# A change to a kernel

A Trainium2 kernel in Tile. Each change is traced through the code before it is run; then its result is given, and at the end why.

## The inputs

From the reference program:

~~~python
kernel_name = 'mk_gnn_preln_d2_gnn_r16_5e939a'
~~~

The reference program's inputs, by name, type and shape:

~~~text
x: float32 [6250, 256]
src: int32 [106250]
dst: int32 [106250]
edge_type_8: int32 [106250]
L0_gnn_W_rel: float32 [3, 8, 256, 256]
L0_gnn_W_root: float32 [3, 256, 256]
L0_gnn_bias: float32 [3, 256]
L1_gnn_Wv: float32 [256, 256]
L1_gnn_bv: float32 [256]
L1_gnn_wq: float32 [256]
L1_gnn_bq: float32 []
L1_gnn_wk: float32 [256]
L1_gnn_bk: float32 []
~~~

## The kernel

This version passes the check below. Parts that the changes do not touch are left out, as marked.

~~~python
import math
from contextlib import ExitStack
import concourse.bass as bass
import concourse.tile as tile
from concourse import mybir
from concourse.bass import ds
from concourse.masks import make_identity
from concourse._compat import with_exitstack
F32 = mybir.dt.float32
BF16 = mybir.dt.bfloat16
I32 = mybir.dt.int32
AF = mybir.ActivationFunctionType
ALU = mybir.AluOpType
AX = mybir.AxisListType
PSUM = bass.MemoryType.PSUM
DRAM = bass.MemoryType.DRAM
P = 128
KS = 19
NO_NODE = 1 << 20
MASKED = -1.0e30
FLOOR = -1.0e29
# ... lines 22 to 28 stand in the diff
GE = 4336
GK = 32
GP = 4
BUDGET = 8.5
STEP = 135
LEAD = 4
WIDE = 191
BITS = 6
OWN = 1024
MOVES = ((1 << BITS) - 1) * 8
def rows_bcast(src: bass.AP, n: int) -> bass.AP:
    return bass.AP(tensor=src.tensor, offset=src.offset, ap=[[0, P], [1, n]])
def nodes_before(e: int, mean: float) -> tuple[int, int]:
    wander = SPREAD * math.sqrt(mean - 1.0) / mean**1.5 * math.sqrt(e)
    return (max(math.floor(e / mean - wander - 1.5), 0) if e else 0,
            math.ceil(e / mean + wander + 1.5) if e else 0)
def general_path(
# ... lines 46 to 61 left out
    spare: bass.AP,
    spare_rows: bass.AP,
):
    nc = tc.nc
    N, D = x.shape
    E = src.shape[0]
    L, R = w_rel.shape[0], w_rel.shape[1]
    KH = D // P
    NT = -(-N // P)
    BP = -(-E // (P * KS))
    EP = BP * KS
    NB = P * BP
    HX = D + 1
    groups = [list(range(g, min(g + 4, NT))) for g in range(0, NT, 4)]
    def rows(t: int) -> int:
        return min(P, N - t * P)
    consts = ctx.enter_context(tc.tile_pool(name="consts", bufs=1))
    dram = ctx.enter_context(tc.tile_pool(name="dram", bufs=1, space=DRAM))
    accp = ctx.enter_context(tc.tile_pool(name="accp", bufs=1))
# ... lines 81 to 87 left out
    etab = dram.tile([NB + P, 3 * KS], I32)
    xr = dram.tile([N, R * D], F32)
    hx = dram.tile([N, HX], F32)
    xr_rows = xr.rearrange("n (r e) -> (n r) e", e=D)
    first0 = consts.tile([1, NT], I32)
    first = consts.tile([1, NT], I32)
    span_i = consts.tile([1, 1], I32)
    with tc.tile_pool(name="prep", bufs=1) as prep, \
            tc.tile_pool(name="prep_ps", bufs=1, space=PSUM) as prep_ps:
        def load_edges(name: str, a: bass.AP, fill: int):
            s = prep.tile([P, EP], I32, name=name)
            nc.vector.memset(s, fill)
            full, rest = divmod(E, EP)
# ... lines 101 to 112 left out
        et = prep.tile([P, BP, 3, KS], I32)
        nc.vector.scalar_tensor_tensor(et[:, :, 0, :], src_s, float(R), typ_s,
                                       op0=ALU.mult, op1=ALU.add)
# ... lines 116 to 119 left out
        pad = prep.tile([P, 3 * KS], I32)
# ... lines 121 to 129 left out
        up = prep.tile([P, BP], F32)
        down = prep.tile([P, BP], F32)
        for t_, base, step, n, mult in ((begins, 0, P, NT, 0), (ends, P, P, NT, 0),
                                        (up, 1, 1, BP, BP), (down, NB, -1, BP, -BP)):
# ... lines 134 to 136 left out
        over_t = lambda a: a.unsqueeze(1).to_broadcast(shape)
        over_b = lambda a: a.unsqueeze(2).to_broadcast(shape)
# ... lines 139 to 144 left out
        nc.vector.tensor_tensor(key, has, over_t(up), ALU.mult)
# ... lines 146 to 154 left out
        nc.tensor.transpose(r_ps, k_max.to_broadcast([P, P]), ident)
        lo_r = prep.tile([1, NT], F32)
        nc.vector.tensor_scalar(lo_r, r_ps[0:1, NT:2 * NT], -1.0, float(NB),
                                op0=ALU.mult, op1=ALU.add)
# ... lines 159 to 162 left out
    span = nc.values_load(span_i, min_val=0, max_val=NB)
    acc = accp.tile([P, NT, D], F32)
    def windows(body):
        nc.vector.tensor_copy(first, first0)
        with tc.For_i(0, span, P):
            with tc.tile_pool(name="ewp", bufs=4) as ewp:
                for t in range(NT):
                    at = nc.sync.value_load(first[0:1, t:t + 1], min_val=0, max_val=NB)
                    ew = ewp.tile([P, 3 * KS], I32, name="ew")
                    nc.sync.dma_start(ew, etab[ds(at, P), :])
# ... lines 173 to 177 left out
    def gather(to: bass.AP, table: bass.AP, index: bass.AP):
        nc.gpsimd.indirect_dma_start(
            out=to, out_offset=None, in_=table,
            in_offset=bass.IndirectOffsetOnAxis(ap=index, axis=0))
    by_edge = [P, KS, P]
    nodes_b = iota_n.unsqueeze(1).to_broadcast(by_edge)
    def load_x(pool, ts: list[int]):
        xt = pool.tile([P, 4, D], F32, name="xt")
# ... lines 186 to 208 left out
    def relu_t(pool, ps_pool, a: bass.AP):
        pt = ps_pool.tile([P, KH, P], F32, name="pt", bufs=2)
# ... lines 211 to 215 left out
    with tc.tile_pool(name="weights", bufs=2) as wp:
        def load_weights(l: int):
            wr = wp.tile([P, KH, R, D], F32, name="wr")
            for k in range(KH):
                nc.sync.dma_start(
                    wr[:, k], w_rel[l, :, k * P:(k + 1) * P, :].rearrange("r p e -> p r e"))
            wo = wp.tile([P, KH, D], F32, name="wo")
            nc.sync.dma_start(wo, w_root[l].rearrange("(k p) e -> p k e", p=P))
            bb = wp.tile([P, D], F32, name="bb")
            nc.sync.dma_start(bb, rows_bcast(bias[l], D))
            return wr, wo, bb
        def transform(pool, ps_pool, t: int, ht: bass.AP, weights):
            wr, wo, bb = weights
            xs = pool.tile([P, R * D], F32, name="xs", bufs=1)
            for g in range(R // 2):
# ... lines 231 to 234 left out
                to = xs[:, 2 * g * D:(2 * g + 2) * D]
# ... lines 236 to 244 left out
        weights = load_weights(0)
        with tc.tile_pool(name="tw", bufs=2) as tw, \
                tc.tile_pool(name="tps", bufs=2, space=PSUM) as tps:
            for ts in groups:
                xt = load_x(tw, ts)
# ... lines 250 to 252 left out
        for l in range(L):
            if l + 1 < L:
                weights = load_weights(l + 1)
            with tc.tile_pool(name="sw", bufs=2) as sw, \
                    tc.tile_pool(name="sps", bufs=2, space=PSUM) as sps:
                def add_messages(t: int, ew, local):
                    msg = spare_rows[:, :KS, :]
                    for j in range(KS):
                        gather(msg[:, j, :], xr_rows, ew[:, j:j + 1])
                    hot = sw.tile(by_edge, F32, name="hot")
# ... lines 263 to 270 left out
            if l + 1 < L:
                with tc.tile_pool(name="tw", bufs=2) as tw, \
                        tc.tile_pool(name="tps", bufs=2, space=PSUM) as tps:
# ... lines 274 to 281 left out
    for to, of in ((bv_s, bv), (wq_s, wq), (wk_s, wk)):
# ... lines 283 to 285 left out
    for to, of in ((bq_s, bq), (bk_s, bk)):
# ... lines 287 to 294 left out
    with tc.tile_pool(name="hw", bufs=3) as hw, \
            tc.tile_pool(name="hps", bufs=2, space=PSUM) as hps:
        for ts in groups:
            xt = load_x(hw, ts)
# ... lines 299 to 318 left out
    with tc.tile_pool(name="aw", bufs=2) as aw, \
            tc.tile_pool(name="aps", bufs=2, space=PSUM) as aps:
# ... lines 321 to 399 left out
):
    nc = tc.nc
    N, D = x.shape
    E = src.shape[0]
    L, R = w_rel.shape[0], w_rel.shape[1]
    KH = D // P
    HX = D + 1
    NT = -(-N // P)
    NG = E // GE
    REST = E - NG * GE
    KR = -(-math.ceil(REST * (1 - N / E) + 4) // P) if REST else 0
    NC = NG * GK + KR
    PB = GP * GK
    NB = -(-NC // PB)
    NW = -(-(NC - LAST) // CW) + 1
# ... lines 415 to 417 left out
    sizes = [k for _, n, _, k in runs for _ in range(n)]
    first_c = [sum(sizes[:t]) for t in range(NW)]
    NA = -(-CW // PART)
    mean = NC * P / N
    near = [(nodes_before(P * k, mean)[0], nodes_before(P * k + P, mean)[1]) for k in range(PART)]
    far = [nodes_before(P * PART * a, mean) for a in range(NA)]
# ... lines 424 to 427 left out
    spans = {n: P if n > PART else P // 2 for n in ranges}
# ... lines 429 to 431 left out
    WMAX = R * max(b - a for a, b in near)
    WMAX_W = max(b - a for n in ranges for a, b in ranges_w[n])
# ... lines 434 to 436 left out
    keep = ctx.enter_context(tc.tile_pool(name="keep", bufs=1))
    dram = ctx.enter_context(tc.tile_pool(name="tables", bufs=1, space=DRAM))
# ... lines 439 to 445 left out
    tab = [dram.tile([N + P, 3 * D], BF16, name=f"tab{i}") for i in range(L)]
    hx = dram.tile([N + P, HX], F32, name="hx")
    xa = dram.tile([N + P, D], F32, name="xa")
    src_t = keep.tile([P, NC], I32)
    seg = keep.tile([P, NC], F32)
    seg_p = keep.tile([P, NW], F32)
# ... lines 452 to 456 left out
    base_i = keep.tile([1, NW], I32)
    part_i = keep.tile([1, NA, NW], I32)
# ... lines 459 to 469 left out
    raws = ctx.enter_context(tc.tile_pool(name="raws", bufs=1, side="right")).tile(
# ... lines 471 to 487 left out
    nw = first.enter_context(tc.tile_pool(name="nw", bufs=4))
    xts = []
    def load_x(eng):
        ts = groups[len(xts)]
        xt = nw.tile([P, 4, D], F32, name="xt", bufs=7)
# ... lines 493 to 502 left out
    def statistics(g: int):
        n = len(groups[g])
        xt = xts[g]
# ... lines 506 to 544 left out
    def high(g: int):
        n = len(groups[g])
        xt = xts[g]
# ... lines 548 to 553 left out
    def less(g: int, part: int):
        n = len(groups[g])
        xt, hml = xts[g][:, :n, :], ready[g]
# ... lines 557 to 594 left out
    with tc.tile_pool(name="prep", bufs=1) as prep, \
            tc.tile_pool(name="prep_ps", bufs=1, space=PSUM) as prep_ps, \
            tc.tile_pool(name="moves", bufs=1, space=PSUM) as mps:
        WL = WIDE + 2
        LB = NG // GP
        def load_edges(name: str, a: bass.AP, front: int, fill: int, eng):
# ... lines 601 to 603 left out
            def load(to: bass.AP, g: int, i: int, dims):
                at = a.offset + g * GE + i * STEP - LEAD
# ... lines 606 to 634 left out
        for _ in range(2):
# ... lines 636 to 638 left out
        for _ in range(5):
# ... lines 640 to 680 left out
        diag = prep.tile([PB, NB, PB], F32)
# ... lines 682 to 692 left out
        ahead = prep.tile([PB, NB, WIDE], I32)
        word = prep.tile([PB, NB, WIDE], I32)
        nxt = prep.tile([PB, NB, WIDE], I32, name="nxt")
        some = prep.tile([PB, NB, WIDE], I32, name="some")
# ... lines 697 to 703 left out
        def compact(bs: slice):
# ... lines 705 to 740 left out
            for k in range(BITS):
                m = mps.tile([PB, 4, WIDE], I32, name="m")
                s_, n1 = 1 << k, n - (1 << k)
# ... lines 744 to 758 left out
        def turned(name: str, only: int | None = None):
            for b in range(0, NB, 4) if only is None else [only]:
                pt = prep_ps.tile([P, 4 * PB], F32, name="turn", bufs=3)
# ... lines 762 to 767 left out
        def tables():
# ... lines 769 to 800 left out
            nc.vector.tensor_scalar_mul(seg_b, b_ps, float(R))
            yield 1.5
            over = prep.tile([PB, NB, P], F32, name="part", bufs=2).rearrange("p b c -> p (b c)")[:, :NC]
            for (at, l_v, n), (_, d_v, _), (_, sg_v, _), (_, st_v, _), (_, o_v, _) in zip(
                    by_window(loc), by_window(dst_t), by_window(seg), by_window(seg_t),
                    by_window(over)):
                shape = [P, at.stop - at.start, n]
                nc.vector.scalar_tensor_tensor(
                    l_v, d_v, 1.0 / R, base_b[:, at].unsqueeze(2).to_broadcast(shape),
                    op0=ALU.mult, op1=ALU.subtract)
                for k in range(0, n, PART):
                    z = min(k + PART, n)
                    nc.vector.tensor_tensor(
                        sg_v[:, :, k:z], st_v[:, :, k:z],
                        seg_b[:, k // PART, at].unsqueeze(2).to_broadcast(shape[:2] + [z - k]),
                        ALU.subtract)
                nc.vector.tensor_tensor(sg_v, sg_v, lows[n].unsqueeze(1).to_broadcast(shape),
                                        ALU.subtract)
                nc.vector.tensor_tensor(o_v, sg_v, wides[n].unsqueeze(1).to_broadcast(shape),
# ... lines 820 to 822 left out
            nc.vector.memset(seg_p[:, 0:1], -1.0)
            for at, view in in_front(dst_t):
                nc.vector.scalar_tensor_tensor(loc_p[:, at], view, 1.0 / R, base_b[:, at],
                                               op0=ALU.mult, op1=ALU.subtract)
            for at, view in in_front(seg_t):
                nc.vector.tensor_tensor(seg_p[:, at], view, seg_b[:, 0, at], ALU.subtract)
# ... lines 829 to 831 left out
            counts = viol[:PB, 20:23]
# ... lines 833 to 836 left out
            def at_most(a: bass.AP, most: float):
                v = next(vs)
# ... lines 839 to 841 left out
            def at_least(a: bass.AP, least: float):
                v = next(vs)
                v = viol[:a.shape[0], v:v + 1]
                nc.vector.tensor_reduce(v, a, AX.X if len(a.shape) == 2 else AX.XY, ALU.min)
                nc.vector.tensor_scalar(v, v, -1.0, least - 0.5, op0=ALU.mult, op1=ALU.add)
            def count_of():
                i = next(ns)
                return counts[:, i:i + 1]
            at_most(over, -1.0)
            scr = prep.tile([P, NC], F32, name="low_b")
            nc.vector.scalar_tensor_tensor(scr, seg, float(-4 * OWN), seg, op0=ALU.is_gt, op1=ALU.mult)
            at_least(scr, 0.0)
            yield 2.9
            least = prep.tile([PB, NB, WIDE + 1], F32, name="some")
# ... lines 856 to 859 left out
            nc.vector.tensor_scalar_add(counts, counts, -0.5)
            for rows_, bs in ((PB, slice(0, LB)), (NG % GP * GK + KR, slice(LB, LB + 1))):
                at_least(ahead[:rows_, bs, 0], float(OWN))
                at_most(ahead[:rows_, bs, WIDE - 1], float(OWN + (1 << BITS) - 1))
            end = GE - 1 - (GK - 1) * STEP + LEAD
            for rows_, bs in ((PB, slice(0, LB)), (NG % GP * GK, slice(LB, LB + 1))):
                if rows_:
                    t_ = prep.tile([PB, NB], F32, name="t_", bufs=2)
                    nc.vector.tensor_scalar(t_[:rows_, bs], ahead[:rows_, bs, end], -1.0,
                                            float(OWN + end - (P - 1)), op0=ALU.mult, op1=ALU.add)
# ... lines 870 to 872 left out
            if REST:
                at_most(first_d[:, LB:LB + 1], float(N - (REST - KR * P)))
            yield 1.5
            for a in range(1, NA):
                at_least(part_f[:, a, :NW - 1], float(far[a][0]))
                at_most(part_f[:, a, :NW - 1], float(far[a][1]))
            row = prep.tile([1, NW], F32)
            nc.vector.tensor_sub(row, front, base)
            at_most(row, -1.0)
            row = prep.tile([1, NW], F32)
            nc.vector.tensor_sub(row[:, :NW - 1], base[:, 1:], base[:, :NW - 1])
            at_most(row[:, :NW - 1], float(P))
            at_most(base[:, 0:1], 0.0)
            at_most(base[:, NW - 2:NW - 1], float(N - P))
            at_most(base[:, NW - 1:NW], float(N - 1))
            at_least(base[:, NW - 1:NW], float(N - spans[LAST]))
# ... lines 889 to 893 left out
            nc.tensor.transpose(bad_ps, bad.to_broadcast([P, P]), ident)
# ... lines 895 to 903 left out
            nc.vector.tensor_add(lane_w, lane, base_b[:, NW - 1:NW])
            nc.vector.tensor_copy(last_i, lane_w)
            nc.vector.tensor_scalar_min(lane_w, lane_w, float(N - 1))
            nc.vector.tensor_copy(last_c, lane_w)
            yield 0.4
        def index():
            for b in range(0, NB, 4):
# ... lines 911 to 914 left out
                for pt, cs in turned("src", b):
                    nc.vector.tensor_scalar_min(src_t[:, cs], pt, float(N - 1))
                for t in range(NW):
                    if cs.start <= first_c[t] + raw_k[t][0] < cs.stop:
                        gather_raw(raws[:, t, 0, :], t, 0)
                yield 0.4
            for name in ("at", "rel", "own"):
# ... lines 922 to 924 left out
        work = index()
        for g in range(by_act):
            pass_on(g, work, BUDGET)
        for _ in work:
            pass
    more = ctx.enter_context(tc.tile_pool(name="more", bufs=1, side="right")).tile(
        [P, MORE, 1, D], F32)
    for t in range(MORE):
        gather_raw(more[:, t, 0, :], t, 1)
    def raw_rows(t: int, j: int) -> bass.AP:
        return (more if j else raws)[:, t]
    for g in range(by_act, len(groups) + 3):
        pass_on(g, iter(()), 0.0)
    first.close()
    def ordered_path():
        cst = path.enter_context(tc.tile_pool(name="cst", bufs=1))
        cps = path.enter_context(tc.tile_pool(name="cps", bufs=1, space=PSUM))
        up = cps.tile([P, WMAX], F32)
        nc.vector.tensor_copy(up, up_s)
        k_n = cst.tile([P, NW], F32)
        loops = cst.tile([P, NW, P], BF16)
# ... lines 946 to 954 stand in the diff
            nc.vector.scalar_tensor_tensor(first, after[0:1, 0:1], 0.0, base[:, t:t + 1],
                                           op0=ALU.mult, op1=ALU.add)
            return nc.sync.value_load(first[0:1, 0:1], min_val=0,
                                      max_val=N - P if t < NW - 1 else N - 1)
# ... lines 959 to 965 stand in the diff
            one = s.enter_context(tc.tile_pool(name="ones", bufs=1))
            gps = s.enter_context(tc.tile_pool(name="gps", bufs=2, space=PSUM))
            ops = s.enter_context(tc.tile_pool(name="ops", bufs=1, space=PSUM))
            AHEAD = 5
            FROM, UPTO = 2, CW - 3
# ... lines 971 to 997 stand in the diff
                for (w, b, _, _), w_of, b_of in zip(heads, (wq, wk), (bq, bk)):
                    nc.sync.dma_start(w, rows_bcast(w_of, D))
                    nc.sync.dma_start(b, rows_bcast(b_of, 1))
            def turn_heads():
                for w, b, u, c in heads:
                    scr = rp.tile([P, D], F32, name="scr")
                    col = rp.tile([P, KH], F32, name="col")
                    diag = rp.tile([P, KH, P], F32, name="x_t", bufs=2)
                    pt = ops.tile([P, KH, P], F32, name="pt")
                    for h in range(KH):
                        nc.vector.scalar_tensor_tensor(
                            scr, wv_s[:, h, :], 1.0, w, op0=ALU.mult, op1=ALU.mult,
                            accum_out=col[:, h:h + 1])
                        nc.vector.tensor_scalar(diag[:, h, :], ident, col[:, h:h + 1], None,
                                                op0=ALU.mult)
                        nc.tensor.matmul(pt[:, h, :], ones_p, diag[:, h, :], start=(h == 0),
                                         stop=(h == KH - 1), skip_group_check=True)
                    nc.scalar.copy(u, pt.rearrange("p h f -> p (h f)"))
                    nc.vector.scalar_tensor_tensor(scr, bv_s, 1.0, w, op0=ALU.mult, op1=ALU.mult,
                                                   accum_out=c)
                    nc.vector.tensor_add(c, c, b)
            def norm_split(msg: bass.AP, xr: bass.AP):
                mv, std = moments(rp, xr, 1)
                yield
                nc.vector.reciprocal(std[:, :1], std[:, :1])
                rstd = std
                v = xr[:, 0, :]
                nc.vector.tensor_scalar(v, v, mv[:, 0, 0:1], rstd[:, 0:1], op0=ALU.subtract,
                                        op1=ALU.mult)
                nc.scalar.activation(msg[:, 0, :], v, AF.Relu)
                yield
                nc.vector.scalar_tensor_tensor(v, v, 0.0, msg[:, 0, :], op0=ALU.max,
                                               op1=ALU.subtract)
                nc.scalar.copy(msg[:, 1, :], v)
                yield
                nc.vector.tensor_sub(msg[:, 2, :], v, msg[:, 1, :])
                yield
            def count_loops(t: int):
                n = sizes[t]
                c0 = first_c[t]
                width = max(hi - lo for lo, hi in ranges_w[n])
                rel = op.tile([P, CW], F32, name="rel")
                nc.vector.tensor_sub(rel[:, :n], loc[:, c0:c0 + n], lows_n[n])
                hot = op.tile([P, CW, WMAX_W], BF16, name="hot_n")
                nc.vector.tensor_tensor(
                    hot[:, :n, :width], up[:, :width].unsqueeze(1).to_broadcast([P, n, width]),
                    rel[:, :n].unsqueeze(2).to_broadcast([P, n, width]), ALU.is_equal)
                yield
                pl = ops.tile([P, P], F32, name="pl")
                for k, (lo, hi) in enumerate(ranges_w[n]):
                    nc.tensor.matmul(pl[:, lo:hi], own[:, c0 + k:c0 + k + 1].to_broadcast([P, P]),
                                     hot[:, k, :hi - lo], start=(k == 0), stop=(k == n - 1),
                                     skip_group_check=True)
                    if k % 2:
                        yield
                nc.scalar.copy(loops[:, t, :spans[n]], pl[:, :spans[n]])
                yield
            def own_rows(t: int, xt: bass.AP, ag: bass.AP):
                m = spans[sizes[t]]
                x_t = rp.tile([P, KH, P], F32, name="x_t", bufs=2)
                pt = ops.tile([P, KH, P], F32, name="pt")
                for k in range(KH):
                    for i in range(3):
                        nc.tensor.matmul(pt[:, k, :m], xt[:m, i, k * P:(k + 1) * P],
                                         ident_b[:m, :m], start=(k == 0 and i == 0),
                                         stop=(k == KH - 1 and i == 2), skip_group_check=True)
                nc.scalar.copy(x_t[:, :, :m], pt[:, :, :m])
                if m == P:
                    nc.scalar.copy(ag[:, :, :, P:], zeros)
                yield x_t
                for r in range(R):
                    nc.vector.scalar_tensor_tensor(
                        ag[:, :, r, :m], loops[:, t, :m].unsqueeze(1).to_broadcast([P, KH, m]),
                        float(r + 1), x_t[:, :, :m], op0=ALU.is_equal, op1=ALU.mult)
                    if r % 3 == 2:
                        yield x_t
            def evacuate(bank, ag: bass.AP, at, m: int):
# ... lines 1075 to 1088 stand in the diff
                po = ops.tile([P, D], F32, name="po")
                done = 0
                for i in range(parts):
                    upto = len(todo) * (i + 1) // parts
                    for r, h in todo[done:upto]:
                        if r < R:
                            nc.tensor.matmul(po[:m], ag[:, h, r, :m], wr[:, h, r, :],
                                             start=(r == 0 and h == 0), stop=False,
                                             skip_group_check=True)
                        else:
                            nc.tensor.matmul(po[:m], x_t[:, h, :m], wo[:, h, :], start=False,
                                             stop=(h == KH - 1), skip_group_check=True)
                    done = upto
                    yield
                v = rp.tile([P, D], F32, name="v")
                nc.vector.tensor_add(v[:m], po[:m], bb[:m])
                if not last:
                    hml = rp.tile([P, 3, D], BF16, name="hml")
# ... lines 1107 to 1110 left out
                    nc.scalar.copy(hml[:m, 1, :], v[:m])
                    yield
                    nc.vector.tensor_sub(hml[:m, 2, :], v[:m], hml[:m, 1, :])
                    nc.sync.dma_start(tab[l + 1][ds(at, m), :],
                                      hml[:m].rearrange("p s d -> p (s d)"))
                    return
                x1 = rp.tile([P, 1, D], F32, name="x1")
                nc.vector.scalar_tensor_tensor(x1[:m, 0, :], v[:m], 0.0, x0[:m], op0=ALU.max,
                                               op1=ALU.add)
                mv, rstd = moments(rp, x1, 1, m)
                nc.sync.dma_start(xa[ds(at, m), :], x1[:m, 0, :])
                yield
                nc.vector.reciprocal(rstd[:m, :1], rstd[:m, :1])
                shift = rp.tile([P, 1], F32, name="shift")
                nc.vector.scalar_tensor_tensor(shift[:m], mv[:m, 0, 0:1], -1.0, rstd[:m, 0:1],
                                               op0=ALU.mult, op1=ALU.mult)
                row = rp.tile([P, HX], F32, name="row")
                nc.scalar.activation(row[:m, :D], x1[:m, 0, :], AF.Relu, bias=shift[:m],
                                     scale=rstd[:m, 0:1])
                yield
                scr = rp.tile([P, D], F32, name="scr")
                qk = rp.tile([P, 2], F32, name="qk")
                for c, (_, _, u, off) in enumerate(heads):
                    nc.vector.scalar_tensor_tensor(scr[:m], row[:m, :D], 1.0, u[:m], op0=ALU.mult,
                                                   op1=ALU.mult, accum_out=qk[:m, c:c + 1])
                    to = k_n[:m, t:t + 1] if c else row[:m, D:HX]
                    nc.vector.tensor_add(to, qk[:m, c:c + 1], off[:m])
                    if c == 0:
                        nc.sync.dma_start(hx[ds(at, m), :], row[:m])
            order = [(t, k) for t in range(NW) for k in range(sizes[t])]
            for _ in count_loops(0):
                pass
            in_hand = count_loops(1)
# ... lines 1144 to 1261 stand in the diff
            cp = s.enter_context(tc.tile_pool(name="logits", bufs=2))
            rp = s.enter_context(tc.tile_pool(name="rows2", bufs=2))
            aps = s.enter_context(tc.tile_pool(name="aps", bufs=1, space=PSUM))
            NE = CW + 2
            ahead = None
            for t in range(NW):
                n, m = sizes[t], spans[sizes[t]]
                refs = [] if ahead is None else [(ahead, loc_p[:, t:t + 1])]
                for k in range(n):
                    c = first_c[t] + k
                    msg = mp.tile([P, HX], F32, name="head")
                    gather(msg, hx, src_t[:, c:c + 1])
                    refs.append((msg, loc[:, c:c + 1]))
                ahead = refs[-1][0]
                mine = rp.tile([P, HX], F32, name="mine")
                refs.append((mine, lane))
                chunks = [list(range(g, min(g + 4, len(refs)))) for g in range(0, len(refs), 4)]
                sm = rp.tile([P, 8], F32, name="sm")
                k2 = sm[:m, 0:1]
                k1 = k_n[:m, t:t + 1]
                nc.vector.tensor_scalar_mul(k2, k1, SLOPE)
                c_t = cp.tile([P, NE * P], F32, name="c")
                tops = rp.tile([P, 4], F32, name="tops")
                for g, js in enumerate(chunks):
                    pq = aps.tile([P, 4, P], F32, name="pq", bufs=3)
                    for i, j in enumerate(js):
                        other = ep.tile([P, P], F32, name="other")
                        nc.vector.tensor_scalar(other[:, :m], up[:, :m], refs[j][1], None,
                                                op0=ALU.not_equal)
                        if j == 0:
                            at = at_base(t, other)
                            xt = rp.tile([P, D], F32, name="xt")
                            nc.sync.dma_start(xt[:m], xa[ds(at, m), :])
                            nc.vector.tensor_add(xt[:m], xt[:m], bv_s[:m])
                            nc.sync.dma_start(mine, hx[ds(at, P), :])
# ... lines 1297 to 1300 left out
                    flat = pq[:m, :len(js), :].rearrange("p j e -> p (j e)")
                    to = c_t[:m, js[0] * P:(js[-1] + 1) * P]
                    nc.scalar.activation(to, flat, AF.Identity, scale=SLOPE, bias=k2)
                    nc.vector.tensor_reduce(tops[:m, g:g + 1], flat, AX.X, ALU.max)
                    nc.vector.scalar_tensor_tensor(to, flat, k1, to, op0=ALU.add, op1=ALU.max)
# ... lines 1306 to 1308 left out
                nc.vector.tensor_scalar(m2, top, SLOPE, k2, op0=ALU.mult, op1=ALU.add)
                nc.vector.scalar_tensor_tensor(neg, top, k1, m2, op0=ALU.add, op1=ALU.max)
# ... lines 1311 to 1314 left out
                for g, js in enumerate(chunks):
                    pe = aps.tile([P, 4, P], F32, name="pe", bufs=2)
                    for i, j in enumerate(js):
# ... lines 1318 to 1320 left out
                    if g % 2:
                        nc.scalar.copy(ex[:, :len(js), :m], pe[:, :len(js), :m])
                    else:
                        nc.vector.tensor_copy(ex[:, :len(js), :m], pe[:, :len(js), :m])
                    for i, j in enumerate(js):
                        for h in range(KH):
                            nc.tensor.matmul(
                                pf[:, h, :m], refs[j][0][:, h * P:(h + 1) * P], ex[:, i, :m],
                                start=(j == 0 and h == 0),
                                stop=(j == len(refs) - 1 and h == KH - 1), skip_group_check=True)
                fs = rp.tile([P, KH, P], F32, name="fs")
                nc.scalar.copy(fs[:, :, :m], pf[:, :, :m])
# ... lines 1333 to 1338 left out
                y = rp.tile([P, D], F32, name="y")
                nc.vector.scalar_tensor_tensor(y[:m], po[:m], inv, xt[:m], op0=ALU.mult,
                                               op1=ALU.add)
                if t < NW - 1:
                    nc.sync.dma_start(out[ds(at, m), :], y[:m])
                else:
                    nc.gpsimd.indirect_dma_start(
                        out=out, out_offset=bass.IndirectOffsetOnAxis(ap=last_i[:m], axis=0),
                        in_=y[:m], in_offset=None, bounds_check=N - 1, oob_is_err=False)
    unordered = nc.values_load(bad_i, min_val=0, max_val=1)
# ... lines 1349 to 1351 left out
    with cmp.Else():
        with ExitStack() as path:
            general_path(path, tc, x, src, dst, edge_type, w_rel, w_root, bias, wv, bv, wq, bq,
                         wk, bk, out, raws[:, :, 0, :], more[:, :, 0, :])
_INS = ["x", "src", "dst", "edge_type_8", "L0_gnn_W_rel", "L0_gnn_W_root", "L0_gnn_bias",
        "L1_gnn_Wv", "L1_gnn_bv", "L1_gnn_wq", "L1_gnn_bq", "L1_gnn_wk", "L1_gnn_bk"]
def kernel(**inputs):
# ... lines 1359 to 1365 left out
    for name in _INS:
# ... lines 1367 to 1370 left out
        args.append(nc.dram_tensor(f"in_{name}_dram", a.shape, _mybir.dt.from_np(a.dtype),
# ... lines 1372 to 1378 left out
~~~

## The check

Each version is built for the chip and then run in the instruction-level simulator with its race detector on. The run must end, and the outputs must be finite and agree with the reference within bounds. A version can fail by a data race, a semaphore race, a deadlock, NaN or inf, wrong values, a read of memory that it has not written, or a refusal by the build. The simulator fills memory that was never written with NaN and refuses most reads of bytes that still belong to an earlier tile. Tile gives a tile its slot at its first write; tiles of one tag take their slots in the order in which the code first writes them, while other ready work may be reordered; a deadlock over slots is found when the kernel is built.

## Change 1, to the kernel above

~~~diff
--- before.py
+++ after.py
@@ -22,7 +22,7 @@
 EPS = 1e-5
 SLOPE = 0.2
 CW = 14
-LAST = 5
+LAST = 12
 MORE = 20
 PART = 5
 SPREAD = 4.25
@@ -946,9 +946,9 @@
         wv_s = cst.tile([P, KH, D], F32)
         bv_s = cst.tile([P, D], F32)
         bs = path.enter_context(tc.tile_pool(name="bs", bufs=3))
-        def gather(to: bass.AP, table: bass.AP, index: bass.AP):
+        def gather(to: bass.AP, table: bass.AP, index: bass.AP, upto: int = N):
             nc.gpsimd.indirect_dma_start(
-                out=to, out_offset=None, in_=table[:N, :],
+                out=to, out_offset=None, in_=table[:upto, :],
                 in_offset=bass.IndirectOffsetOnAxis(ap=index, axis=0))
         def at_base(t: int, after: bass.AP):
             first = bs.tile([1, 1], I32, name="first")
@@ -959,7 +959,7 @@
         with ExitStack() as s:
             s.enter_context(tc.manual_schedule())
             wp = s.enter_context(tc.tile_pool(name="weights", bufs=1))
-            mp = s.enter_context(tc.tile_pool(name="msgs", bufs=23))
+            mp = s.enter_context(tc.tile_pool(name="msgs", bufs=22))
             op = s.enter_context(tc.tile_pool(name="hots", bufs=2))
             ap_ = s.enter_context(tc.tile_pool(name="aggs", bufs=2))
             rp = s.enter_context(tc.tile_pool(name="rows", bufs=1))
@@ -971,27 +971,71 @@
             STEPS = UPTO + 3
             RAW = 6
             heads = []
+            W_ROWS = KH * R + KH + 1
+            spare = [raws[:, i, 0, :] for i in range((L - 1) * W_ROWS, NW)]
             for name in ("q", "k"):
-                heads.append([one.tile([P, D], F32, name=f"w{name}"),
-                              one.tile([P, 1], F32, name=f"b{name}"),
-                              one.tile([P, D], F32, name=f"u{name}"),
-                              one.tile([P, 1], F32, name=f"c{name}")])
+                heads.append([spare.pop(), one.tile([P, 1], F32, name=f"b{name}"),
+                              spare.pop(), one.tile([P, 1], F32, name=f"c{name}")])
             zeros = one.tile([P, KH, R, LANES - P], F32)
             nc.vector.memset(zeros, 0.0)
             ones_p = one.tile([P, P], F32)
             nc.vector.memset(ones_p, 1.0)
             ident_b = one.tile([P, P], BF16)
             nc.vector.tensor_copy(ident_b, ident)
+            LATE = N - P
+            EARLY = sizes[0] - 1
+            parts_e = [range(a, min(a + PART, EARLY)) for a in range(0, EARLY, PART)]
+            src_f = one.tile([P, EARLY], F32)
+            nc.vector.tensor_scalar_add(src_f, src_t[:, :EARLY], float(-LATE))
+            known = one.tile([P, EARLY], F32)
+            nc.vector.tensor_single_scalar(known, src_f, -0.5, op=ALU.is_le)
+            src_e = one.tile([P, EARLY], I32)
+            nc.vector.tensor_tensor(src_e, src_t[:, :EARLY], known, ALU.mult)
+            seg_e = one.tile([P, EARLY], F32)
+            nc.vector.scalar_tensor_tensor(seg_e, seg[:, :EARLY], 1e6, known, op0=ALU.add,
+                                           op1=ALU.mult)
+            nc.vector.tensor_scalar_add(seg_e, seg_e, -1e6)
+            late = one.tile([P, len(parts_e), P * R // 2], BF16)
+            def count_late(a: int, bank, hots):
+                ks = parts_e[a]
+                oh = op.tile([P, PART, P], BF16, name="oh", bufs=1)
+                nc.vector.tensor_tensor(
+                    oh[:, :len(ks)], up[:, :P].unsqueeze(1).to_broadcast([P, len(ks), P]),
+                    src_f[:, ks[0]:ks[-1] + 1].unsqueeze(2).to_broadcast([P, len(ks), P]),
+                    ALU.is_equal)
+                for j, k in enumerate(ks):
+                    lo, hi = ranges[sizes[0]][k]
+                    nc.tensor.matmul(bank[:, 0, R * lo:R * hi], oh[:, j, :],
+                                     hots[k][0][:, :R * (hi - lo)], start=(j == 0),
+                                     stop=(j == len(ks) - 1), skip_group_check=True)
+                nc.scalar.copy(late[:, a, :R * hi], bank[:, 0, :R * hi])
+            def add_late(a: int, bank, xl, ag: bass.AP):
+                hi = ranges[sizes[0]][parts_e[a][-1]][1]
+                for h in range(KH):
+                    for s_ in range(3):
+                        nc.tensor.matmul(bank[:, h, :R * hi], xl[:, s_, h * P:(h + 1) * P],
+                                         late[:, a, :R * hi], start=(s_ == 0), stop=(s_ == 2),
+                                         skip_group_check=True)
+                evacuate(bank, ag, None if a == 0 else part_of(0, a), hi)
+            def part_of(t: int, a: int):
+                return nc.vector.value_load(part_i[0:1, a, t:t + 1], min_val=far[a][0],
+                                            max_val=far[a][1])
             def load_weights(l: int):
-                wr = wp.tile([P, KH, R, D], F32, name="wr")
+                if l == 0:
+                    wr = wp.tile([P, KH, R, D], F32, name="wr")
+                    wo = wp.tile([P, KH, D], F32, name="wo")
+                    bb = wp.tile([P, D], F32, name="bb")
+                else:
+                    i = (l - 1) * W_ROWS
+                    wr = raws[:, i:i + KH * R, 0, :].rearrange("p (k r) d -> p k r d", k=KH)
+                    wo = raws[:, i + KH * R:i + KH * R + KH, 0, :]
+                    bb = raws[:, i + KH * R + KH, 0, :]
                 for k in range(KH):
                     nc.sync.dma_start(
                         wr[:, k], w_rel[l, :, k * P:(k + 1) * P, :].rearrange("r p e -> p r e"))
-                wo = wp.tile([P, KH, D], F32, name="wo")
                 nc.sync.dma_start(wo, w_root[l].rearrange("(k p) e -> p k e", p=P))
-                bb = wp.tile([P, D], F32, name="bb")
                 nc.sync.dma_start(bb, rows_bcast(bias[l], D))
-                return wr, wo, bb
+                weights[l] = wr, wo, bb
             def load_head():
                 nc.sync.dma_start(wv_s, wv.rearrange("(k p) e -> p k e", p=P))
                 nc.sync.dma_start(bv_s, rows_bcast(bv, D))
@@ -1075,14 +1119,14 @@
                 to = ag[:, :, :, :m] if at is None else ag[:, :, :, ds(at, m)]
                 nc.vector.tensor_tensor(
                     to, to, bank[:, :, :R * m].rearrange("p h (n r) -> p h r n", r=R), ALU.add)
-            def finish(l: int, at, x_t: bass.AP, x0, ag: bass.AP, weights, t: int):
-                wr, wo, bb = weights
+            def finish(l: int, at, x_t: bass.AP, x0, ag: bass.AP, t: int):
+                wr, wo, bb = weights[l]
                 m = spans[sizes[t]]
                 last = l + 1 == L
                 if last and x0 is None:
                     x0 = rp.tile([P, D], F32, name="x0")
                     nc.sync.dma_start(x0, x[ds(at, P), :])
-                for _ in range(FROM):
+                for _ in range(FROM if t or l == 0 else FROM + len(parts_e)):
                     yield
                 parts = UPTO - FROM
                 todo = [(r, h) for r in range(R) for h in range(KH)] + [(R, h) for h in range(KH)]
@@ -1144,118 +1188,136 @@
             next(in_hand)
             raw_m = {}
             made = []
+            weights = {}
+            hots: list[tuple[bass.AP, bass.AP | None]] = []
+            def make_hots():
+                l, i = divmod(len(hots), NC)
+                t, k = order[i]
+                n = min(2, sizes[t] - k)
+                hot_p = None
+                if k == 0 and t > 0:
+                    hot_p = op.tile([P, R], BF16, name="hot_p", bufs=3)
+                    nc.vector.tensor_scalar(hot_p, up[:, :R], seg_p[:, t:t + 1], None,
+                                            op0=ALU.is_equal)
+                if l and t == 0 and k < EARLY:
+                    n = min(n, EARLY - k)
+                    of = seg_e
+                else:
+                    of = seg
+                width = R * max(hi - lo for lo, hi in ranges[sizes[t]][k:k + n])
+                pair = op.tile([P, 2, WMAX], BF16, name="hots", bufs=5)
+                nc.vector.tensor_tensor(
+                    pair[:, :n, :width], up[:, :width].unsqueeze(1).to_broadcast([P, n, width]),
+                    of[:, i:i + n].unsqueeze(2).to_broadcast([P, n, width]), ALU.is_equal)
+                for j in range(n):
+                    hots.append((pair[:, j, :], hot_p if j == 0 else None))
+            while len(hots) < AHEAD:
+                make_hots()
+            unfinished = []
+            to_copy = []
+            own_of = {}
+            bank = part_at = ag = x0 = x_t = rows_of = counts = xl = ag_e = None
+            def load_own(l: int, t: int):
+                at = nc.sync.value_load(base_i[0:1, t:t + 1], min_val=0 if t < NW - 1 else LATE,
+                                        max_val=N - P if t < NW - 1 else N - 1)
+                xt = rp.tile([P, 3, D], BF16, name="xt", bufs=2)
+                nc.sync.dma_start(xt.rearrange("p s d -> p (s d)"), tab[l][ds(at, P), :])
+                own_of[l, t] = (at, xt)
+            def add(bank, msg, hot, lo: int, hi: int, begin: bool):
+                for h in range(KH):
+                    for s_ in range(3):
+                        nc.tensor.matmul(
+                            bank[:, h, lo:hi], msg[:, s_, h * P:(h + 1) * P],
+                            hot[:, :hi - lo], start=(begin and s_ == 0), stop=False,
+                            skip_group_check=True)
+            load_own(0, 0)
+            load_weights(0)
             for l in range(L):
-                hots: list[tuple[bass.AP, bass.AP | None]] = []
-                def make_hots():
-                    i = len(hots)
-                    t, k = order[i]
-                    n = min(2, sizes[t] - k)
-                    hot_p = None
-                    if k == 0 and t > 0:
-                        hot_p = op.tile([P, R], BF16, name="hot_p", bufs=3)
-                        nc.vector.tensor_scalar(hot_p, up[:, :R], seg_p[:, t:t + 1], None,
-                                                op0=ALU.is_equal)
-                    width = R * max(hi - lo for lo, hi in ranges[sizes[t]][k:k + n])
-                    pair = op.tile([P, 2, WMAX], BF16, name="hots", bufs=5)
-                    nc.vector.tensor_tensor(
-                        pair[:, :n, :width], up[:, :width].unsqueeze(1).to_broadcast([P, n, width]),
-                        seg[:, i:i + n].unsqueeze(2).to_broadcast([P, n, width]), ALU.is_equal)
-                    for j in range(n):
-                        hots.append((pair[:, j, :], hot_p if j == 0 else None))
-                while len(hots) < AHEAD:
-                    make_hots()
                 ahead = None
-                unfinished = []
-                to_copy = []
-                bank = part_at = ag = x0 = x_t = rows_of = counts = None
-                own_of = {}
-                def load_own(t: int):
-                    at = nc.sync.value_load(base_i[0:1, t:t + 1], min_val=0,
-                                            max_val=N - P if t < NW - 1 else N - 1)
-                    m = spans[sizes[t]]
-                    xt = rp.tile([P, 3, D], BF16, name="xt", bufs=2)
-                    nc.sync.dma_start(xt[:m].rearrange("p s d -> p (s d)"),
-                                      tab[l][ds(at, m), :])
-                    own_of[t] = (at, xt)
-                load_own(0)
-                weights = load_weights(l)
-                if l == L - 1:
-                    load_head()
                 for i, (t, k) in enumerate(order):
                     n = sizes[t]
                     final = t == NW - 1
                     lo, hi = ranges[n][k]
+                    early = l > 0 and t == 0 and k < EARLY
                     if k == 0:
-                        at, xt = own_of.pop(t)
+                        at, xt = own_of.pop((l, t))
                         ag = ap_.tile([P, KH, R, LANES], F32, name="ag")
                         rows_of = own_rows(t, xt, ag)
                         counts = in_hand
                         if l == 0 and t + 2 < NW:
                             in_hand = count_loops(t + 2)
                         if l == L - 1 and final:
-                            x0 = one.tile([P, D], F32, name="x0_last")
+                            x0 = spare.pop()
                             gather(x0, x, last_c)
+                        if l == 0 and t in (NW - 16, NW - 8):
+                            load_weights(1 if t == NW - 16 else 2)
+                        if l == L - 1 and t == 0:
+                            load_head()
                     if k % PART == 0:
                         bank = gps.tile([P, KH, P * R // 2], F32, name="bank")
-                    def add(msg, hot, lo: int, hi: int, begin: bool):
-                        for h in range(KH):
-                            for s_ in range(3):
-                                nc.tensor.matmul(
-                                    bank[:, h, lo:hi], msg[:, s_, h * P:(h + 1) * P],
-                                    hot[:, :hi - lo], start=(begin and s_ == 0), stop=False,
-                                    skip_group_check=True)
                     if l == 0 and k in raw_k[t]:
                         msg = raw_m.pop(k)
                     else:
                         msg = mp.tile([P, 3, D], BF16, name="msg")
-                        gather(msg.rearrange("p s d -> p (s d)"), tab[l], src_t[:, i:i + 1])
-                    if len(hots) < min(i + AHEAD, len(order)):
+                        to = msg.rearrange("p s d -> p (s d)")
+                        if early:
+                            gather(to, tab[l], src_e[:, i:i + 1], LATE)
+                        else:
+                            gather(to, tab[l], src_t[:, i:i + 1])
+                    if len(hots) < min(l * NC + i + AHEAD, L * NC):
                         make_hots()
-                    hot, hot_p = hots[i]
+                    hot, hot_p = hots[l * NC + i]
                     if hot_p is not None:
-                        add(ahead, hot_p, 0, R, True)
-                    add(msg, hot, R * lo, R * hi, k % PART == 0 and hot_p is None)
+                        add(bank, ahead, hot_p, 0, R, True)
+                    add(bank, msg, hot, R * lo, R * hi, k % PART == 0 and hot_p is None)
                     ahead = msg
                     for c in to_copy:
                         evacuate(*c)
                     to_copy = []
                     if k % PART == 0:
-                        part_at = None if k == 0 else nc.vector.value_load(
-                            part_i[0:1, k // PART, t:t + 1], min_val=far[k // PART][0],
-                            max_val=far[k // PART][1])
+                        part_at = None if k == 0 else part_of(t, k // PART)
                     if k % PART == PART - 1 or k == n - 1:
                         to_copy.append((bank, ag, part_at, hi))
+                    if l == 0 and t == 0:
+                        for a, ks in enumerate(parts_e):
+                            if k == ks[-1]:
+                                count_late(a, gps.tile([P, KH, P * R // 2], F32, name="bank"), hots)
+                    if l and t == 0 and k == n - 1:
+                        xl = rp.tile([P, 3, D], BF16, name="xl")
+                        nc.sync.dma_start(xl.rearrange("p s d -> p (s d)"), tab[l][LATE:N, :])
+                        ag_e = ag
+                    if l and t == 1 and 0 <= k - FROM < len(parts_e):
+                        add_late(k - FROM,
+                                 gps.tile([P, KH, P * R // 2], F32, name="bank"), xl, ag_e)
                     if l == 0:
                         for j, r in enumerate(raw_k[t]):
                             if k == max(r - RAW, 0):
                                 raw_m[r] = op.tile([P, 3, D], BF16, name="raw_m", bufs=2)
                                 made.append(norm_split(raw_m[r], raw_rows(t, j)))
                         for f in list(made):
-                            for _ in range(2 if final else 1):
-                                if next(f, "done") == "done":
-                                    made.remove(f)
-                                    break
+                            if next(f, "done") == "done":
+                                made.remove(f)
                         if k == CW - 4:
                             next(in_hand, None)
                         if k:
                             next(counts, None)
                     for _ in range(0 if k == 0 else 2 if final else 1):
                         x_t = next(rows_of, x_t)
-                    if k == CW // 2 and not final:
-                        load_own(t + 1)
-                    for _ in range(-(-STEPS // (n - 1)) if final else 1):
+                    for _ in range(2 if final or early else 1):
                         for f in list(unfinished):
                             if next(f, "done") == "done":
                                 unfinished.remove(f)
-                    if l == L - 1 and i == CW // 2:
+                    if k == CW // 2 and (not final or l + 1 < L):
+                        load_own(l + final, 0 if final else t + 1)
+                    if l == L - 1 and t == 1 and k == CW // 2:
                         turn_heads()
                     if k == n - 1:
-                        unfinished.append(finish(l, at, x_t, x0, ag, weights, t))
-                for c in to_copy:
-                    evacuate(*c)
-                for f in unfinished:
-                    for _ in f:
-                        pass
+                        unfinished.append(finish(l, at, x_t, x0, ag, t))
+            for c in to_copy:
+                evacuate(*c)
+            for f in unfinished:
+                for _ in f:
+                    pass
         with ExitStack() as s:
             mp = s.enter_context(tc.tile_pool(name="heads", bufs=48))
             ep = s.enter_context(tc.tile_pool(name="edges", bufs=6))
~~~

### Trace

**Step 1, the diff in order.**
- `LAST` goes from 5 to 12, which changes the size of the last window.
- `gather` gains `upto`, which slices the DRAM table.
- `msgs` goes from 23 to 22 buffers.
- Head vectors `w` and `u`, and `x0`, become rows of `raws` through `spare`.
- New tiles `src_f`, `known`, `src_e`, `seg_e`, `late` are added in `one`. New tags are `oh` (op, 1 buffer) and `xl` (rp).
- New `count_late` and `add_late` use tag `bank` in `gps` (2 slots).
- `load_weights` puts layers 1 and 2 into `raws`.
- `finish` reads `weights[l]` and waits `len(parts_e)` more steps for window 0 of later layers.
- The layer loop no longer drains `unfinished` between layers. `hots`, `own_of` and `to_copy` run across layers.
- `load_own` for the next layer is issued in the final window.
- `turn_heads` moves from `i == CW // 2` to `t == 1 and k == CW // 2`. It touches tags `scr`, `col`, `x_t`, `pt`.

**Step 2, early index arithmetic.** `known` is 1 where src < N-128. `src_e` is src or 0, and `seg_e` is seg or -1e6. Adding and subtracting 1e6 keeps integers exact in fp32. A late edge gathers row 0 with an all-zero hot row, so it contributes nothing. `_e` tiles are written before `make_hots` reads them.

**Step 3, the pairs in `hots`.** Tag `hots` has 5 buffers, each holding two columns. Taking `sizes[0]` as 14, `EARLY` is 13 and the parts are 0-4, 5-9, 10-12. Does `count_late` hold too many? At k=4 the list must reach 9, so pairs (0,1) to (8,9) exist: five. At k=9 it must reach 14, and pairs (4,5) to (12,13) are needed: again five. At k=12 only (10,11) to (16,17) are needed. It fits exactly.

**Step 4, `bank` slots.** At l=0, t=0, k=4 the main bank is queued in `to_copy`, and `count_late` takes the second slot, which `nc.scalar.copy(late...)` frees. The k=5 bank takes that slot, and the first is then evacuated. k=9 and k=12 repeat this. In a later layer, t=1, k=2, 3, 4 each use the second slot, with `evacuate` at once; the next bank waits only on an evacuation already issued. No cycle here.

**Step 5, accumulation in the new banks.** `start=(j == 0)` clears the whole 2 KiB bank's bits for the quadrants written, so later columns with clear bits overwrite and overlapping ones add, as the Trainium skill's PSUM page states. Each `h` in `add_late` has its own 512-column bank with `R = 8`. Copying counts to BF16 is exact for small integers.

**Step 6, the delayed `finish` of window 0.** For l>0, t=0 it yields `FROM + len(parts_e)` = 5 times. Appended at t=0, k=13, it is stepped once per k in t=1. Steps at k=0 to 4 consume the five yields. `add_late` at k=2, 3, 4 precedes the first matmul, which is at k=5. The late messages therefore reach `ag` in time.

**Step 7, layer boundary.** Early gathers read `table[:LATE]`; the final window's store starts at `at` with `min_val` LATE, so it does not block them. Window NW-2's finish advances two steps per k in the final window. `load_own` for layer l+1 comes at k=7, after that finish (11 steps to its last matmul, then its stores). `xl` reads `LATE:N` at t=0, k=13; the previous final window's finish advances two steps per `early` k, so its store has been issued.

**Step 8, `raws` as weights.** Rows 0 to W_ROWS-1 are overwritten at t = NW-16, the next W_ROWS at NW-8. Readers in window t use row t. Whether NW exceeds what this needs rests on N and E. No finding is drawn.

**Step 9, moved `turn_heads`.** It makes `diag = rp.tile([P, KH, P], F32, name="x_t", bufs=2)`, the tag `own_rows` uses for `x_t`. Who holds the two slots at l=L-1, t=1, k=7?
- `x_t` of t=0: read by `finish` through `(R, h)`, the last entries of `todo`. With `UPTO = CW - 3` = 11 and `FROM` = 2 there are 9 parts. D is two blocks (the `gps`, `ops` and `up` tiles then fill eight banks), so `todo` has 18 entries, two per part. Part 0 is at k=5, part 2 at k=7, and part 8, the one that reads `x_t`, at k=13. Live.
- `x_t` of t=1: first written when `rows_of` is first advanced, at k=1 (`range(0 if k == 0 ...)`). It is read by `own_rows` afterwards and by `finish` for t=1 during t=2. Live.

So `diag` is a third tile on two slots.

**Step 10, can the wait be met?** `diag` is first written by `nc.vector.tensor_scalar(diag[:, h, :], ident, ...)`, which must wait for the t=0 `x_t` release. That release needs the matmul `po ... x_t[:, h, :m], wo[...]` issued at k=13. Ahead of it in TensorE's order stands `nc.tensor.matmul(pt[:, h, :], ones_p, diag[:, h, :], ...)` from k=7, which needs `diag`. The block is under `s.enter_context(tc.manual_schedule())`, whose name says the written order is kept. TensorE's matmuls start and complete in program order (the Trainium skill's TensorE page), so the later one cannot pass. VectorE is likewise strict FIFO, and work behind the blocked write stays behind. This is a cycle.

**Step 11, was this so before?** Formerly `turn_heads` ran at t=0, k=7 after the previous layer's finishes were drained. Only the t=0 `x_t` was live, one slot was free, and the two `diag` tiles took turns. Even with the carried-over finish, t=0 takes two steps per k, so the old `x_t` ends at k=5. The shift to t=1 is what removes the free slot. A smaller `FROM` delay would not matter: part 8 would then fall at k=10, still after 7.

**Step 12, remaining places.** `scr` and `col` are short-lived in `turn_heads`. Its result `u` is read in window 0's finish after part 8, so a correct value would be ready.

**Step 13, weighing.** The slot cycle on `x_t` is certain if written order is kept, and it is found at the build, before any value is computed. The `raws` reuse is left open, but that would come later. The forecast is a deadlock over the two `x_t` slots.

Verdict before the run: it deadlocks (chance of passing: 13 in 100).

### Result

The version deadlocked.

~~~text
DeadlockException: Deadlock detected!
Tile x_t_30971 (needed by I-30974, InstTensorScalarPtr from kernel.py::1055) is waiting for a slot of tag 'x_t' (without tag= or offset=, a tile's tag is its name) of pool 'rows' (bufs=2); all of that tag's slots are held by x_t_30565, x_t_30814.
Tile msg_31412 (needed by I-31415, InstDMACopy from kernel.py::950) is waiting for a slot of tag 'msg' (without tag= or offset=, a tile's tag is its name) of pool 'msgs' (bufs=22); all of that tag's slots are held by msg_30995, msg_31009, msg_31022, msg_31048, msg_31060, msg_31074, msg_31088, msg_31120, msg_31145, msg_31170, msg_31185, msg_31202, msg_31224, msg_31238, msg_31261, msg_31275, msg_31288, msg_31314, msg_31335, msg_31352, msg_31371, msg_31392.
If the tiles on a line above must be live at the same time, raise bufs= for their tag or give some of them another tag.
  line 1437, in kernel: with _tile.TileContext(nc) as tc:
~~~

## Trying a fix

Steps 9 to 11 found this: x_t_30971 is the `diag` of `turn_heads`, and x_t_30565 and x_t_30814 are the `x_t` tiles of windows 0 and 1. The `msg` line follows from the blocked TensorE queue. Window 0 offers a free slot without more SBUF.

~~~diff
--- before.py
+++ after.py
@@ -1310,5 +1310,5 @@
                     if k == CW // 2 and (not final or l + 1 < L):
                         load_own(l + final, 0 if final else t + 1)
-                    if l == L - 1 and t == 1 and k == CW // 2:
+                    if l == L - 1 and t == 0 and k == CW // 2:
                         turn_heads()
                     if k == n - 1:
~~~

At t=0 the carried-over `finish` takes two steps per k, so its eleventh step, the last use of the old `x_t`, is at k=5. At k=7 only window 0's `x_t` is live and the two `diag` tiles share the other slot, free again before window 1. `load_head` is issued at k=0, before its readers. No space is added. The reuse of `raws` and later values remain the risk, as the deadlock may have hidden a race there. Chance of passing: 85 in 100.

The patched version passed the check.

The run confirms that one line was enough for the check; the patched version was not run on a chip. The patch cures the fault: `turn_heads` now takes its slot while only window 0's `x_t` is live, and no wait is added. Given up is the move of the head work into window 1. The forecast's k=5 rests on `FROM`, `UPTO` and the two steps per k, which are printed, and not on the length of `todo`: the last of the nine parts always ends with the entries that read `x_t`. In the patched version's run the race detector reported no race on the `raws` rows.

## Why change 1 failed

The deciding rule is the message's: a tile waits while all slots of its tag are held. The Trainium skill's TensorE page adds that matmuls start and complete in program order, and `manual_schedule()` appears to keep the written order, so the release could not come first. Before the change, the call stood in window 0 of the last layer, after the earlier finishes were drained, which left one slot free.

On a chip. The build stops while the instructions are being ordered, so no program exists and nothing reaches a chip.

The trace in hindsight. The forecast was right, by the true cause. Steps 9 and 10 decided it, and their recount holds.

Step 4 is false in "k=9 and k=12 repeat this". At k = 12, `k % PART` is 2 and n - 1 is 13, so nothing is queued; the k = 10 bank is still accumulating while `count_late` takes the other slot.

Step 3 assumed 14 for `sizes[0]`, which is not printed, and step 5 took R = 8. Step 8 left the `raws` rows open for want of `NW`. The failing build could not settle that; the patched version, which keeps those rows, passed with the race detector on.

To carry over. When a call moves to a later window in a manually ordered kernel, recount which tiles of each tag it borrows are still live there: when all slots of the tag are held and their releases are queued behind work that waits for the borrower, none of them can come free.
